# A change to a kernel

A Trainium2 kernel in raw Bass. Each change is traced through the code before it is run; then its result is given, and at the end why.

## The inputs

The reference program's inputs, by name, type and shape:

~~~text
x: float32 [16, 256, 96, 96]
L0_conv_prototypes: float32 [1, 16, 256]
L0_conv_pos_embed: float32 [1, 256, 64, 64]
L0_conv_q_w: float32 [256, 256]
L0_conv_q_b: float32 [256]
L0_conv_k_w: float32 [256, 256]
L0_conv_k_b: float32 [256]
L0_conv_v_w: float32 [256, 256]
L0_conv_v_b: float32 [256]
L0_conv_out_w: float32 [256, 256]
L0_conv_out_b: float32 [256]
L0_conv_dw_w: float32 [256, 1, 3, 3]
L0_conv_bn_g: float32 [256]
L0_conv_bn_b: float32 [256]
L0_conv_bn_mean: float32 [256]
L0_conv_bn_var: float32 [256]
L0_conv_gn_g: float32 [256]
L0_conv_gn_b: float32 [256]
~~~

## The kernel

This version passes the check below.

~~~python
from contextlib import ExitStack
import numpy as np
import concourse.bass as bass
from concourse import mybir
F32 = mybir.dt.float32
F16 = mybir.dt.float16
BF16 = mybir.dt.bfloat16
I32 = mybir.dt.int32
ALU = mybir.AluOpType
ACT = mybir.ActivationFunctionType
AX = mybir.AxisListType.X
B, C, H, W = 16, 256, 96, 96
NP = 16
POS = 64
P = 128
HALVES = C // P
GROUP = C // 8
EPS = 1e-5
ROWS = 32
COLS = 32
BLOCKS = H // ROWS
STRIPS = W // COLS
TILES = HALVES * STRIPS
PIX = ROWS * W
RING = 2 * BLOCKS
PAIRS = B // 2
LAST = B * BLOCKS
UNITS = BLOCKS * HALVES
JT = 4
JROWS = ROWS // JT
SLOT = 2 * NP
TW = W + 4
T2G = 4
PROB_SCALE = 1024.0
WT_SCALE = 256.0
UNSCALE = 1.0 / (PROB_SCALE * WT_SCALE)
PASSES = 2 * 3 + 1
Q_B, K_B, V_B, OUT_B, BN_G, BN_B, BN_MEAN, BN_VAR, GN_G, GN_B = range(10)
def build(nc, x, params, dw, qw, kwT, vwT, owT, protoT, pos, ident, group_mean, out):
    ctx = ExitStack()
    with ctx:
        def sb(name, shape, dt=F32):
            return ctx.enter_context(nc.sbuf_tensor(name, shape, dt))
        def sem(name):
            return ctx.enter_context(nc.semaphore(name))
        ring = sb("ring", [P, RING * HALVES * PIX])
        T = sb("T", [P, 2, ROWS, TW], F16)
        Z = sb("Z", [W, (H + 2) * 2 * SLOT], F16)
        L0 = sb("L0", [P, BLOCKS, JROWS * W])
        Ls = sb("Ls", [P, JROWS * W])
        E = sb("E", [W, ROWS, NP])
        A = sb("A", [W, ROWS, NP])
        G = sb("G", [P, 2, ROWS * COLS])
        junk = sb("junk", [P, PIX], BF16)
        Wt = sb("Wt", [P, HALVES * PASSES, P], F16)
        A32 = sb("A32", [P, HALVES, JT * 32])
        K32 = sb("K32", [P, HALVES, JT * 32])
        idf = sb("idf", [P, P])
        idh = sb("idh", [P, P], F16)
        gmat = sb("gmat", [P, P])
        par = sb("par", [P, 10, HALVES])
        dws = sb("dws", [P, HALVES, 9])
        pT = sb("pT", [P, HALVES, NP])
        vT = sb("vT", [P, HALVES, NP])
        mx = sb("mx", [W, ROWS])
        rs = sb("rs", [W, 2, ROWS])
        ysum = sb("ysum", [P, HALVES, BLOCKS * STRIPS])
        ysq = sb("ysq", [P, HALVES, BLOCKS * 2])
        tot = sb("tot", [P, 2, HALVES])
        gst = sb("gst", [P, 2, HALVES])
        aff = sb("aff", [P, 5, HALVES])
        neghalf = sb("neghalf", [P, HALVES])
        gs = sb("gs", [P, HALVES])
        gb = sb("gb", [P, HALVES])
        osc = sb("osc", [P, HALVES])
        bnw = sb("bnw", [P, 3, HALVES])
        mag = sb("mag", [P, 4, HALVES])
        l0c = sb("l0c", [P, 1])
        SL = HALVES * PIX
        P1 = ring[:, 2 * SL:2 * SL + POS * W].rearrange("p (y x) -> p y x", x=W)
        P0 = ring[:, 3 * SL:3 * SL + POS * POS].rearrange("p (y x) -> p y x", x=POS)
        s6y = ring[:, 3 * SL:3 * SL + POS * W].rearrange("p (y x) -> p y x", x=W)
        posS = ring[:, 4 * SL:4 * SL + HALVES * POS * POS].rearrange("p (h n) -> p h n", h=HALVES)
        s6x = ring[:, 4 * SL:4 * SL + POS * POS].rearrange("p (y x) -> p y x", x=POS)
        s2x = ring[:, 4 * SL + POS * POS:4 * SL + POS * POS * 3 // 2].rearrange("p (y x) -> p y x", x=POS // 2)
        P2 = ring[:, 4 * SL:4 * SL + H * W].rearrange("p (y x) -> p y x", x=W)
        tail = ring[:, 4 * SL + H * W:6 * SL]
        s2y = tail[:, 0:POS // 2 * W].rearrange("p (y x) -> p y x", x=W)
        wS = [tail[:, n * HALVES * C:(n + 1) * HALVES * C].rearrange("p (h n) -> p h n", h=HALVES) for n in range(4)]
        qwS, kwS, vwS, owS = wS
        Wf = G[:, 0, 0:HALVES * PASSES * P // 2].bitcast(F16).rearrange(
            "p (h q s c n) -> p h q s c n", h=HALVES, q=PASSES, s=4, c=2)
        CW = G[:, 1, 0:HALVES * 10 * NP].rearrange("p (h t n) -> p h t n", h=HALVES, n=NP)
        Whi = G[:, 1, 320:480].bitcast(F16).rearrange("p (h t n) -> p h t n", h=HALVES, n=NP)
        Wlo = G[:, 1, 480:640].bitcast(F16).rearrange("p (h t n) -> p h t n", h=HALVES, n=NP)
        conv_ps = ctx.enter_context(nc.psum_tensor("conv_ps", [P, 2, 2, 512], F32))
        out_ps = ctx.enter_context(nc.psum_tensor("out_ps", [P, 2, 512], F32))
        lg_ps = ctx.enter_context(nc.psum_tensor("lg_ps", [P, 512], F32))
        tr_ps = ctx.enter_context(nc.psum_tensor("tr_ps", [P, 512], F32))
        tr16 = tr_ps[:, :].bitcast(F16)
        small_in, weights_in, pos_in = sem("small_in"), sem("weights_in"), sem("pos_in")
        x_in = [sem(f"x_in{k}") for k in range(RING)]
        stored = [sem(f"stored{k}") for k in range(RING * HALVES)]
        pe_setup, vec_setup, act_setup, pool_setup = sem("pe_setup"), sem("vec_setup"), sem("act_setup"), sem("pool_setup")
        vec_step, pool_step = sem("vec_step"), sem("pool_step")
        conv_done, out_done = sem("conv_done"), sem("out_done")
        gelu_done = sem("gelu_done")
        out_added, y_done = sem("out_added"), sem("y_done")
        lg_done, lg_copied = sem("lg_done"), sem("lg_copied")
        t1_done, max_done, sub_done = sem("t1_done"), sem("max_done"), sem("sub_done")
        exp_done, soft_step, probs_ready = sem("exp_done"), sem("soft_step"), sem("probs_ready")
        t2_done, t2_copied = sem("t2_done"), sem("t2_copied")
        sq_done = sem("sq_done")
        tot_done, group_done, group_copied = sem("tot_done"), sem("group_done"), sem("group_copied")
        norm_done = sem("norm_done")
        PE_KV, PE_A, PE_POS, PE_WT = 1, 2, 3, 3 + POS * POS // 512
        VEC_KV, VEC_A, VEC_WF, VEC_WT, VEC_P1, VEC_P2, VEC_L0 = range(1, 8)
        def until(eng, semaphore, value):
            if not isinstance(value, int) or value > 0:
                eng.wait_ge(semaphore, value)
        def halves(k):
            return ring[:, k * SL:(k + 1) * SL].rearrange("p (h y x) -> p h y x", h=HALVES, x=W)
        def passes(eng, body):
            body(0)
            with eng.Fori(1, PAIRS - 1) as i:
                body(i)
            body(PAIRS - 1)
        def fronted(t):
            return not isinstance(t, int) or t < LAST
        block = ctx.enter_context(nc.Block())
        @block.sync
        def _(sp):
            def unit(dram, b, u):
                return dram[b, (u % HALVES) * P:(u % HALVES + 1) * P, (u // HALVES) * ROWS:(u // HALVES + 1) * ROWS, :]\
                    .rearrange("c y x -> c (y x)")
            def place(j, u):
                at = (j * UNITS + u) * PIX
                return ring[:, at:at + PIX]
            def load(b, j, u):
                sp.dma_start(place(j, u), unit(x, b, u)).then_inc(x_in[j * BLOCKS + u // HALVES], 16)
            sp.dma_start(par[:, :, :], params).then_inc(small_in, 16)
            sp.dma_start(pT[:, :, :], protoT.rearrange("(h p) n -> p h n", p=P)).then_inc(small_in, 16)
            for dst, src in ((kwS, kwT), (vwS, vwT), (qwS, qw), (owS, owT)):
                sp.dma_start(dst, src.rearrange("(h p) n -> p h n", p=P)).then_inc(weights_in, 16)
            sp.dma_start(dws[:, :, :], dw).then_inc(small_in, 16)
            sp.dma_start(idf[:, :], ident).then_inc(small_in, 16)
            sp.dma_start(gmat[:, :], group_mean).then_inc(small_in, 16)
            sp.dma_start(posS, pos.rearrange("(h p) n -> p h n", p=P)).then_inc(pos_in, 16)
            for u in range(2 * HALVES):
                load(0, 0, u)
            sp.wait_ge(vec_setup, VEC_P2)
            for u in range(2 * HALVES, UNITS + HALVES):
                load(u // UNITS, u // UNITS, u % UNITS)
            sp.wait_ge(vec_setup, VEC_L0)
            for u in range(HALVES, UNITS):
                load(1, 1, u)
            def store_and_reload(i, j, count, reload):
                for u in range(UNITS + 1):
                    if u < UNITS:
                        until(sp, norm_done, UNITS * (2 * i + j) + u + 1)
                        sp.dma_start(unit(out, 2 * i + j, u), place(j, u)).then_inc(stored[j * UNITS + u], 16)
                    if u and reload:
                        until(sp, stored[j * UNITS + u - 1], 16 * (i + 1))
                        load(2 * i + j + 2, j, u - 1)
            store_and_reload(0, 0, 0, True)
            with sp.Fori(1, PAIRS - 1) as i:
                store_and_reload(i - 1, 1, 0, True)
                store_and_reload(i, 0, 0, True)
            store_and_reload(PAIRS - 2, 1, 0, True)
            store_and_reload(PAIRS - 1, 0, 0, False)
            store_and_reload(PAIRS - 1, 1, 0, False)
            for u in range(RING * HALVES):
                sp.wait_ge(stored[u], 16 * PAIRS)
        @block.gpsimd
        def _(pool):
            nc.gpsimd.memset(K32[:, :, :], 0.0)
            nc.gpsimd.memset(A32[:, :, :], 0.0)
            nc.gpsimd.memset(Wf, 0.0)
            nc.gpsimd.memset(ysq[:, :, :], 0.0)
            nc.gpsimd.memset(neghalf[:, :], -0.5).then_inc(pool_setup, 1)
            nc.gpsimd.memset(Z[:, 0:2 * SLOT], 0.0)
            nc.gpsimd.memset(Z[:, (H + 1) * 2 * SLOT:(H + 2) * 2 * SLOT], 0.0)
            for k in range(2):
                nc.gpsimd.memset(T[:, k, :, 0:2], 0.0)
                nc.gpsimd.memset(T[:, k, :, TW - 2:TW], 0.0)
            pool.wait_ge(small_in, 80)
            nc.gpsimd.tensor_scalar(bnw[:, 0, :], par[:, BN_VAR, :], EPS, None, ALU.add).then_inc(pool_step, 1)
            pool.wait_ge(pool_step, 1)
            pool.wait_ge(pool_setup, 1)
            nc.gpsimd.tensor_tensor(bnw[:, 1, :], bnw[:, 0, :], neghalf[:, :], ALU.pow).then_inc(pool_step, 1)
            pool.wait_ge(pool_step, 2)
            nc.gpsimd.tensor_tensor(bnw[:, 2, :], bnw[:, 1, :], par[:, BN_G, :], ALU.mult).then_inc(pool_setup, 1)
            def normalise(b, j):
                until(pool, group_copied, b + 1)
                mean, msq = gst[:, 0, :], gst[:, 1, :]
                def step(n, inst):
                    pool.drain()
                step(0, nc.gpsimd.tensor_tensor(aff[:, 0, :], mean, mean, ALU.mult))
                step(1, nc.gpsimd.tensor_tensor(aff[:, 0, :], msq, aff[:, 0, :], ALU.subtract))
                step(2, nc.gpsimd.tensor_scalar(aff[:, 0, :], aff[:, 0, :], 0.0, EPS, ALU.max, ALU.add))
                step(3, nc.gpsimd.tensor_tensor(aff[:, 1, :], aff[:, 0, :], neghalf[:, :], ALU.pow))
                step(4, nc.gpsimd.tensor_tensor(aff[:, 2, :], aff[:, 1, :], par[:, GN_G, :], ALU.mult))
                step(5, nc.gpsimd.tensor_tensor(aff[:, 3, :], aff[:, 2, :], mean, ALU.mult))
                step(6, nc.gpsimd.tensor_tensor(aff[:, 4, :], par[:, GN_B, :], aff[:, 3, :], ALU.subtract))
                for u in range(UNITS):
                    h = u % HALVES
                    at_u = ring[:, (j * UNITS + u) * PIX:(j * UNITS + u + 1) * PIX]
                    nc.gpsimd.tensor_scalar(at_u, at_u, aff[:, 2, h:h + 1], aff[:, 4, h:h + 1],
                                            ALU.mult, ALU.add).then_inc(norm_done, 1)
            normalise(0, 0)
            with pool.Fori(1, PAIRS - 1) as i:
                normalise(2 * i - 1, 1)
                normalise(2 * i, 0)
            for b in (B - 3, B - 2, B - 1):
                normalise(b, b % 2)
        @block.tensor
        def _(pe):
            small = conv_ps[:, 0, 0, :]
            pe.wait_ge(small_in, 80)
            pe.wait_ge(weights_in, 64)
            for n, w in enumerate((kwS, vwS)):
                for dh in range(HALVES):
                    for ch in range(HALVES):
                        last = nc.tensor.matmul(small[:, (2 * n + dh) * NP:(2 * n + dh + 1) * NP],
                                                w[:, ch, dh * P:(dh + 1) * P], pT[:, ch, :],
                                                start=ch == 0, stop=ch == HALVES - 1)
            last.then_inc(pe_setup, 1)
            pe.wait_ge(vec_setup, VEC_KV)
            second = conv_ps[:, 0, 1, :]
            for n, (w, r) in enumerate(((qwS, K32), (owS, vT))):
                for ch in range(HALVES):
                    for dh in range(HALVES):
                        nc.tensor.matmul(second[:, (2 * n + ch) * NP:(2 * n + ch + 1) * NP],
                                         w[:, dh, ch * P:(ch + 1) * P], r[:, dh, 0:NP],
                                         start=dh == 0, stop=dh == HALVES - 1)
            for dh in range(HALVES):
                last = nc.tensor.matmul(second[:, 64:65], K32[:, dh, :], par[:, Q_B, dh:dh + 1],
                                        start=dh == 0, stop=dh == HALVES - 1)
            last.then_inc(pe_setup, 1)
            pe.wait_ge(vec_setup, VEC_A)
            pe.wait_ge(pos_in, 16)
            pos_banks = [out_ps[:, 0, :], out_ps[:, 1, :], conv_ps[:, 1, 0, :], conv_ps[:, 1, 1, :]]
            for n in range(POS * POS // 512):
                if n >= 4:
                    pe.wait_ge(act_setup, n - 3)
                for ch in range(HALVES):
                    last = nc.tensor.matmul(pos_banks[n % 4], A32[:, ch, :], posS[:, ch, n * 512:(n + 1) * 512],
                                            start=ch == 0, stop=ch == HALVES - 1)
                last.then_inc(pe_setup, 1)
            pe.wait_ge(vec_setup, VEC_WF)
            for h in range(HALVES):
                turned = conv_ps[:, 0, h, :].bitcast(F16)
                for q in range(PASSES):
                    last = nc.tensor.transpose(turned[:, q * P:(q + 1) * P],
                                               Wf[:, h, q].rearrange("p s c n -> p (s c n)"), idh[:, :])
            last.then_inc(pe_setup, 1)
            def logits(m, k, g):
                if g == 0:
                    pair = (m - k) // RING if isinstance(m, int) else None
                until(pe, x_in[k], x_count(m, k))
                until(pe, sub_done, 2 * m + g)
                xs = halves(k)
                for ch in range(HALVES):
                    for j in range(JT):
                        r0 = j * JROWS + g * (JROWS // 2)
                        last = nc.tensor.matmul(lg_ps[32 * j:32 * j + 32, 0:JROWS // 2 * W], A32[:, ch, 0:32],
                                                xs[:, ch, r0:r0 + JROWS // 2, :],
                                                start=ch == 0, stop=ch == HALVES - 1)
                last.then_inc(lg_done, 1)
            def x_count(m, k):
                return x_of(m, k)
            def x_of(m, k):
                return 32 * ((m - k) // RING + 1) if isinstance(m, int) else m_pair[0] * 32 + 32
            m_pair = [None]
            def turn_logits(m, g):
                until(pe, lg_copied, 2 * m + g + 1)
                for i in range(JROWS // 2):
                    r = g * (JROWS // 2) + i
                    last = nc.tensor.transpose(lg_ps[0:W, i * P:(i + 1) * P], Ls[:, r * W:(r + 1) * W], idf[:, :])
                last.then_inc(t1_done, 1)
            def turn_probs(t, kb, g):
                if g == T2G - 1 and kb < BLOCKS - 1:
                    until(pe, probs_ready, t + 2)
                elif g == 0:
                    until(pe, probs_ready, t + 1)
                until(pe, t2_copied, T2G * t + g)
                for r in range(ROWS // T2G):
                    y = kb * ROWS + g * (ROWS // T2G) + r
                    last = nc.tensor.transpose(tr16[:, r * W:(r + 1) * W],
                                               Z[:, (2 * y + 1) * SLOT:(2 * y + 1) * SLOT + 4 * SLOT], idh[0:W, 0:W])
                last.then_inc(t2_done, 1)
            def group_means(b):
                until(pe, tot_done, 2 * (b + 1))
                nc.tensor.matmul(tr_ps[:, 0:2 * HALVES], gmat[:, :], tot[:, :, :].rearrange("p a h -> p (a h)"),
                                 start=True, stop=True).then_inc(group_done, 1)
            def conv_half(n, h, s, buf, row_half):
                for dx in range(3):
                    for part in range(2):
                        last = nc.tensor.matmul(
                            conv_ps[:, n % 2, row_half, :], Wt[:, h * PASSES + 2 * dx + part, :],
                            T[:, buf, row_half * 16:row_half * 16 + 16, 1 + s * COLS + dx:1 + s * COLS + dx + COLS],
                            start=dx == 0 and part == 0, stop=dx == 2 and part == 1)
                return last
            pe.wait_ge(vec_setup, VEC_L0)
            pe.wait_ge(vec_setup, VEC_WT)
            for m in range(2):
                for g in range(2):
                    logits(m, m, g)
                    turn_logits(m, g)
            pe.wait_ge(pool_setup, 2)
            for g in range(T2G):
                turn_probs(0, 0, g)
            def body(i):
                for k in range(RING):
                    t, kb, m, mk = RING * i + k, k % BLOCKS, RING * i + k + 2, (k + 2) % RING
                    m_pair[0] = i + (k + 2) // RING
                    for n in range(TILES):
                        h, s = divmod(n, STRIPS)
                        at = TILES * t + n
                        if n == 0:
                            until(pe, t2_copied, T2G * (t + 1))
                        until(pe, gelu_done, at - 1)
                        conv_half(n, h, s, k % 2, 0)
                        if n == 0 and fronted(m):
                            logits(m, mk, 0)
                        if n == 1 and fronted(m):
                            turn_logits(m, 0)
                        if n == 1 and kb == 0 and not (isinstance(t, int) and t == 0):
                            until(pe, t2_copied, T2G * (t + 1) + 1)
                            group_means(2 * i + k // BLOCKS - 1)
                        conv_half(n, h, s, k % 2, 1).then_inc(conv_done, 1)
                        until(pe, out_added, at)
                        for row_half in range(2):
                            last = nc.tensor.matmul(
                                out_ps[:, row_half, :], Wt[:, h * PASSES + PASSES - 1, :],
                                T[:, k % 2, row_half * 16:row_half * 16 + 16, 2 + s * COLS:2 + s * COLS + COLS],
                                start=True, stop=True)
                        last.then_inc(out_done, 1)
                        if n == 1 and fronted(m):
                            logits(m, mk, 1)
                        if n == 2 and fronted(m):
                            turn_logits(m, 1)
                        if fronted(t + 1):
                            if n < 3:
                                if n == 1 and kb == 0 and not (isinstance(t, int) and t == 0):
                                    until(pe, group_copied, 2 * i + k // BLOCKS)
                                turn_probs(t + 1, (k + 1) % BLOCKS, n)
                            if n == 4:
                                turn_probs(t + 1, (k + 1) % BLOCKS, 3)
            passes(pe, body)
            group_means(B - 1)
        @block.scalar
        def _(act):
            pos_banks = [out_ps[:, 0, :], out_ps[:, 1, :], conv_ps[:, 1, 0, :], conv_ps[:, 1, 1, :]]
            for n in range(POS * POS // 512):
                act.wait_ge(pe_setup, PE_POS + n)
                nc.scalar.activation(P0[:, n * 8:(n + 1) * 8, :].rearrange("p y x -> p (y x)"), pos_banks[n % 4],
                                     ACT.Copy).then_inc(act_setup, 1)
            act.wait_ge(vec_setup, VEC_L0)
            act.wait_ge(pool_setup, 2)
            def exponent(m):
                act.wait_ge(sub_done, 2 * m + 2)
                nc.scalar.activation(E[:, :, :], E[:, :, :], ACT.Exp).then_inc(exp_done, 1)
            def copy_probs(t, buf, g):
                if g == 0:
                    until(act, out_done, TILES * (t - 1))
                act.wait_ge(t2_done, T2G * t + g + 1)
                nc.scalar.activation(T[:, buf, g * 8:(g + 1) * 8, 2:2 + W],
                                     tr16[:, 0:8 * W].rearrange("p (y x) -> p y x", x=W), ACT.Copy)\
                    .then_inc(t2_copied, 1)
            def square(k, h, c0, c1, slot, count, before):
                act.wait_ge(y_done, count)
                until(act, sq_done, before)
                src = halves(k)[:, h, :, c0:c1]
                nc.scalar.activation(junk[:, 0:ROWS * (c1 - c0)].rearrange("p (y x) -> p y x", y=ROWS), src, ACT.Square,
                                     accum_out=ysq[:, h, (k % BLOCKS) * 2 + slot:(k % BLOCKS) * 2 + slot + 1])\
                    .then_inc(sq_done, 1)
            exponent(0)
            exponent(1)
            for g in range(T2G):
                copy_probs(0, 0, g)
            def body(i):
                for k in range(RING):
                    t = RING * i + k
                    for n in range(TILES):
                        h, s = divmod(n, STRIPS)
                        at = TILES * t + n
                        if n == 0 and not (isinstance(t, int) and t == 0):
                            square((k - 1) % RING, 1, 2 * COLS, W, 1, TILES * t, 3 * t - 1)
                        if n == 3 and fronted(t + 2):
                            exponent(t + 2)
                        act.wait_ge(conv_done, at + 1)
                        until(act, y_done, at - 1)
                        nc.scalar.activation(G[:, n % 2, :], conv_ps[:, n % 2, :, :].rearrange("p a b -> p (a b)"),
                                             ACT.Gelu, bias=gb[:, h:h + 1], scale=gs[:, h:h + 1])\
                            .then_inc(gelu_done, 1)
                        if fronted(t + 1):
                            if n < 3:
                                copy_probs(t + 1, (k + 1) % 2, n)
                            if n == 5:
                                copy_probs(t + 1, (k + 1) % 2, 3)
                        if n == 4:
                            square(k, 0, 0, W, 0, TILES * t + 3, 3 * t)
                        if n == 5:
                            square(k, 1, 0, 2 * COLS, 0, TILES * t + 5, 3 * t + 1)
            passes(act, body)
            square(RING - 1, 1, 2 * COLS, W, 1, TILES * LAST, 3 * LAST - 1)
        @block.vector
        def _(dve):
            count = [0]
            def step(inst):
                count[0] += 1
                inst.then_inc(vec_step, 1)
                dve.wait_ge(vec_step, count[0])
            small = conv_ps[:, 0, 0, :]
            second = conv_ps[:, 0, 1, :]
            dve.wait_ge(small_in, 80)
            dve.wait_ge(pool_setup, 1)
            nc.vector.tensor_copy(idh[:, :], idf[:, :])
            dve.wait_ge(pe_setup, PE_KV)
            for dh in range(HALVES):
                nc.vector.tensor_scalar(K32[:, dh, :].rearrange("p (j n) -> p j n", n=32)[:, :, 0:NP],
                                        small[:, dh * NP:(dh + 1) * NP].unsqueeze(1).to_broadcast([P, JT, NP]),
                                        par[:, K_B, dh:dh + 1], C ** -0.5, ALU.add, ALU.mult)
                last = nc.vector.tensor_scalar(vT[:, dh, :], small[:, (2 + dh) * NP:(3 + dh) * NP],
                                               par[:, V_B, dh:dh + 1], None, ALU.add)
            last.then_inc(vec_setup, 1)
            dve.wait_ge(pe_setup, PE_A)
            for ch in range(HALVES):
                last = nc.vector.tensor_copy(A32[:, ch, :].rearrange("p (j n) -> p j n", n=32)[:, :, 0:NP],
                                             second[:, ch * NP:(ch + 1) * NP].unsqueeze(1).to_broadcast([P, JT, NP]))
            last.then_inc(vec_setup, 1)
            nc.vector.tensor_copy(l0c[:, :], second[:, 64:65])
            for h in range(HALVES):
                last = nc.vector.tensor_scalar(CW[:, h, 9, :], second[:, (2 + h) * NP:(3 + h) * NP],
                                               par[:, OUT_B, h:h + 1], None, ALU.add)
            step(last)
            for h in range(HALVES):
                last = nc.vector.tensor_tensor(CW[:, h, 0:9, :], CW[:, h, 9:10, :].to_broadcast([P, 9, NP]),
                                               dws[:, h, :].unsqueeze(2).to_broadcast([P, 9, NP]), ALU.mult)
            step(last)
            nc.vector.tensor_reduce(mag[:, 0, :], CW[:, :, 0:9, :].rearrange("p h t n -> p h (t n)"), AX, ALU.max,
                                    apply_absolute_value=True)
            step(nc.vector.tensor_reduce(mag[:, 1, :], CW[:, :, 9, :], AX, ALU.max, apply_absolute_value=True))
            step(nc.vector.tensor_scalar(mag[:, 0:2, :], mag[:, 0:2, :], 1e-30, None, ALU.max))
            step(nc.vector.tensor_scalar(mag[:, 0:2, :].bitcast(I32), mag[:, 0:2, :].bitcast(I32), 0x7F800000, None,
                                         ALU.bitwise_and))
            step(nc.vector.reciprocal(mag[:, 2:4, :], mag[:, 0:2, :]))
            for h in range(HALVES):
                nc.vector.tensor_scalar(CW[:, h, 0:9, :], CW[:, h, 0:9, :], mag[:, 2, h:h + 1], WT_SCALE,
                                        ALU.mult, ALU.mult)
                last = nc.vector.tensor_scalar(CW[:, h, 9, :], CW[:, h, 9, :], mag[:, 3, h:h + 1], WT_SCALE,
                                               ALU.mult, ALU.mult)
            step(last)
            step(nc.vector.tensor_copy(Whi, CW))
            step(nc.vector.tensor_tensor(Wlo, CW, Whi, ALU.subtract))
            for h in range(HALVES):
                def fill(q, slot, src, tap):
                    return nc.vector.tensor_copy(Wf[:, h, q, slot], src[:, h, tap:tap + 1, :].to_broadcast([P, 2, NP]))
                for dx in range(3):
                    fill(2 * dx, 0, Whi, dx)
                    fill(2 * dx, 1, Whi, 3 + dx)
                    fill(2 * dx, 2, Wlo, 3 + dx)
                    fill(2 * dx, 3, Whi, 6 + dx)
                    fill(2 * dx + 1, 0, Wlo, dx)
                    fill(2 * dx + 1, 3, Wlo, 6 + dx)
                fill(PASSES - 1, 1, Whi, 9)
                last = fill(PASSES - 1, 2, Wlo, 9)
            last.then_inc(vec_setup, 1)
            dve.wait_ge(pool_setup, 2)
            step(nc.vector.tensor_tensor(gb[:, :], par[:, BN_MEAN, :], bnw[:, 2, :], ALU.mult))
            nc.vector.tensor_tensor(gb[:, :], par[:, BN_B, :], gb[:, :], ALU.subtract)
            step(nc.vector.tensor_tensor(gs[:, :], mag[:, 0, :], bnw[:, 2, :], ALU.mult))
            nc.vector.tensor_scalar(gs[:, :], gs[:, :], UNSCALE, None, ALU.mult)
            nc.vector.tensor_scalar(osc[:, :], mag[:, 1, :], UNSCALE, None, ALU.mult)
            dve.wait_ge(pe_setup, PE_WT)
            for h in range(HALVES):
                last = nc.vector.tensor_copy(Wt[:, h * PASSES:(h + 1) * PASSES, :].rearrange("p q c -> p (q c)"),
                                             conv_ps[:, 0, h, :].bitcast(F16)[:, 0:PASSES * P])
            last.then_inc(vec_setup, 1)
            def resize(dst, src, sixth, half, at):
                m = POS // 2
                def mix(o, whole, part, by):
                    return nc.vector.scalar_tensor_tensor(out=o, in0=whole, scalar=by, in1=part, op0=ALU.mult, op1=ALU.add)
                nc.vector.tensor_scalar(sixth, src, 1.0 / 6.0, None, ALU.mult)
                nc.vector.tensor_copy(at(dst, 0, 1), at(src, 0, 1))
                nc.vector.tensor_copy(at(dst, 3 * m - 1, 3 * m), at(src, 2 * m - 1, 2 * m))
                step(nc.vector.tensor_scalar(half, at(src, 1, 2 * m, 2), 0.5, None, ALU.mult))
                mix(at(dst, 3, 3 * m, 3), at(src, 2, 2 * m, 2), at(sixth, 1, 2 * m - 1, 2), 5.0 / 6.0)
                mix(at(dst, 1, 3 * m, 3), at(src, 0, 2 * m, 2), half, 0.5)
                return mix(at(dst, 2, 3 * m - 1, 3), at(src, 1, 2 * m - 1, 2), at(sixth, 2, 2 * m, 2), 5.0 / 6.0)
            def cols(a, lo, hi, by=1):
                return a[:, :, lo:hi:by]
            def rows(a, lo, hi, by=1):
                return a[:, lo:hi:by, :]
            dve.wait_ge(act_setup, POS * POS // 512)
            resize(P1, P0, s6x, s2x, cols).then_inc(vec_setup, 1)
            dve.wait_ge(vec_setup, VEC_P1)
            resize(P2, P1, s6y, s2y, rows).then_inc(vec_setup, 1)
            dve.wait_ge(vec_setup, VEC_P2)
            for kb in range(BLOCKS):
                for j in range(JT):
                    r0 = kb * ROWS + j * JROWS
                    last = nc.vector.tensor_scalar(L0[32 * j:32 * j + 32, kb, :],
                                                   P2[32 * j:32 * j + 32, r0:r0 + JROWS, :].rearrange("p y x -> p (y x)"),
                                                   l0c[32 * j:32 * j + 32, :], None, ALU.add)
            last.then_inc(vec_setup, 1)
            dve.wait_ge(vec_setup, VEC_L0)
            HALF = JROWS // 2 * W
            def add_l0(m, kb, g):
                dve.wait_ge(lg_done, 2 * m + g + 1)
                until(dve, t1_done, 2 * m + g - 1)
                nc.vector.tensor_tensor(Ls[:, g * HALF:(g + 1) * HALF], lg_ps[:, 0:HALF],
                                        L0[:, kb, g * HALF:(g + 1) * HALF], ALU.add).then_inc(lg_copied, 1)
            def subtract_max(m, g):
                dve.wait_ge(t1_done, 2 * m + g + 1)
                lg = lg_ps[0:W, :].rearrange("x (i j n) -> x i j n", i=JROWS // 2, n=32)[:, :, :, 0:NP]
                most = mx[:, g * 16:(g + 1) * 16].rearrange("x (i j) -> x i j", j=JT)
                nc.vector.tensor_reduce(most, lg, AX, ALU.max).then_inc(max_done, 1)
                dve.wait_ge(max_done, 2 * m + g + 1)
                dst = E[:, :, :].rearrange("x (j i) n -> x i j n", i=JROWS)[:, g * 4:(g + 1) * 4]
                nc.vector.tensor_tensor(dst, lg, most.unsqueeze(3).to_broadcast([W, JROWS // 2, JT, NP]),
                                        ALU.subtract).then_inc(sub_done, 1)
            SOFT = 5
            def softmax(m, kb):
                at = SOFT * m
                def chain(n, inst):
                    inst.then_inc(soft_step, 1)
                    dve.wait_ge(soft_step, at + n + 1)
                dve.wait_ge(exp_done, m + 1)
                chain(0, nc.vector.tensor_reduce(rs[:, 0, :], E[:, :, :], AX, ALU.add))
                chain(1, nc.vector.reciprocal(rs[:, 1, :], rs[:, 0, :]))
                chain(2, nc.vector.scalar_tensor_tensor(out=A[:, :, :], in0=E[:, :, :], scalar=PROB_SCALE,
                                                        in1=rs[:, 1, :].unsqueeze(2).to_broadcast([W, ROWS, NP]),
                                                        op0=ALU.mult, op1=ALU.mult))
                r0 = 1 + kb * ROWS
                z = Z[:, r0 * 2 * SLOT:(r0 + ROWS) * 2 * SLOT].rearrange("x (y d c n) -> x y d c n", d=2, c=2, n=NP)
                until(dve, t2_done, T2G * (m - 2))
                chain(3, nc.vector.tensor_copy(z[:, :, 0, 0, :], A[:, :, :]))
                chain(4, nc.vector.tensor_tensor(z[:, :, 0, 1, :], A[:, :, :], z[:, :, 0, 0, :], ALU.subtract))
                zz = Z[:, r0 * 2 * SLOT:(r0 + ROWS) * 2 * SLOT].rearrange("x (y d n) -> x y d n", d=2, n=SLOT)
                nc.vector.tensor_copy(zz[:, :, 1, :], zz[:, :, 0, :]).then_inc(probs_ready, 1)
            def add_out(k, n, at):
                h, s = divmod(n, STRIPS)
                dve.wait_ge(out_done, at + 1)
                v = halves(k)[:, h, :, s * COLS:(s + 1) * COLS]
                nc.vector.scalar_tensor_tensor(out=v, in0=out_ps[:, :, :].rearrange("p a (y x) -> p (a y) x", x=COLS),
                                               scalar=osc[:, h:h + 1], in1=v, op0=ALU.mult, op1=ALU.add)\
                    .then_inc(out_added, 1)
            def add_gelu(k, n, at):
                h, s = divmod(n, STRIPS)
                dve.wait_ge(gelu_done, at + 1)
                dve.wait_ge(out_added, at + 1)
                v = halves(k)[:, h, :, s * COLS:(s + 1) * COLS]
                c = (k % BLOCKS) * STRIPS + s
                nc.vector.scalar_tensor_tensor(out=v, in0=G[:, n % 2, :].rearrange("p (y x) -> p y x", x=COLS), scalar=1.0,
                                               in1=v, op0=ALU.mult, op1=ALU.add, accum_out=ysum[:, h, c:c + 1])\
                    .then_inc(y_done, 1)
            def sum_image(t, b):
                dve.wait_ge(sq_done, 3 * t)
                dve.wait_ge(y_done, TILES * t)
                nc.vector.tensor_reduce(tot[:, 0, :], ysum[:, :, :], AX, ALU.add).then_inc(tot_done, 1)
                nc.vector.tensor_reduce(tot[:, 1, :], ysq[:, :, :], AX, ALU.add).then_inc(tot_done, 1)
                dve.wait_ge(tot_done, 2 * (b + 1))
            def take_means(b):
                dve.wait_ge(group_done, b + 1)
                until(dve, norm_done, UNITS * (b - 1) + 1)
                nc.vector.tensor_copy(gst[:, :, :].rearrange("p a h -> p (a h)"), tr_ps[:, 0:2 * HALVES])\
                    .then_inc(group_copied, 1)
            for m in range(2):
                for g in range(2):
                    add_l0(m, m, g)
                    subtract_max(m, g)
                softmax(m, m)
            def body(i):
                for k in range(RING):
                    t, m = RING * i + k, RING * i + k + 2
                    mb = (k + 2) % BLOCKS
                    b = 2 * i + k // BLOCKS - 1
                    image_ended = k % BLOCKS == 0 and not (isinstance(t, int) and t == 0)
                    for n in range(TILES):
                        at = TILES * t + n
                        if n == 1 and image_ended:
                            sum_image(t, b)
                        if not (n == 0 and isinstance(t, int) and t == 0):
                            add_gelu((k - (n == 0)) % RING, (n - 1) % TILES, at - 1)
                        if fronted(m):
                            if n == 0:
                                add_l0(m, mb, 0)
                            if n == 1:
                                subtract_max(m, 0)
                            if n == 2:
                                add_l0(m, mb, 1)
                            if n == 3:
                                subtract_max(m, 1)
                            if n == 4:
                                softmax(m, mb)
                        if n == 1 and image_ended:
                            take_means(b)
                        add_out(k, n, at)
            passes(dve, body)
            add_gelu(RING - 1, TILES - 1, TILES * LAST - 1)
            sum_image(LAST, B - 1)
            take_means(B - 1)
def kernel(**inputs):
    import concourse.bacc as bacc
    from concourse.bass_utils import run_bass_kernel_spmd
    a = {k.removeprefix("L0_conv_"): np.asarray(v) for k, v in inputs.items()}
    vectors = np.stack([a[n] for n in ("q_b", "k_b", "v_b", "out_b", "bn_g", "bn_b", "bn_mean", "bn_var", "gn_g", "gn_b")])
    same_group = np.kron(np.eye(P // GROUP), np.ones((GROUP, GROUP)))
    arrays = {
        "x": a["x"],
        "params": vectors.reshape(10, HALVES, P).transpose(2, 0, 1),
        "dw": a["dw_w"].reshape(HALVES, P, 9).transpose(1, 0, 2),
        "qw": a["q_w"],
        "kwT": a["k_w"].T,
        "vwT": a["v_w"].T,
        "owT": a["out_w"].T,
        "protoT": a["prototypes"][0].T,
        "pos": a["pos_embed"].reshape(C, POS * POS),
        "ident": np.eye(P, dtype=np.float32),
        "group_mean": (same_group / (GROUP * H * W)).astype(np.float32),
    }
    arrays = {f"in_{k}": np.ascontiguousarray(v) for k, v in arrays.items()}
    nc = bacc.Bacc("TRN2", target_bir_lowering=False, num_devices=1)
    args = [nc.dram_tensor(k, v.shape, mybir.dt.from_np(v.dtype), kind="ExternalInput").ap() for k, v in arrays.items()]
    out = nc.dram_tensor("out", (B, C, H, W), F32, kind="ExternalOutput").ap()
    build(nc, *args, out)
    r = run_bass_kernel_spmd(nc, [arrays], core_ids=[0])
    return r.results[0]["out"]
~~~

## The check

Each version is built for the chip and then run in the instruction-level simulator with its race detector on. The run must end, and the outputs must be finite and agree with the reference within bounds. A version can fail by a data race, a semaphore race, a deadlock, NaN or inf, wrong values, a read of memory that it has not written, or a refusal by the build. The simulator fills memory that was never written with NaN and refuses most reads of bytes that still belong to an earlier tile.

## Change 1, to the kernel above

~~~diff
--- before.py
+++ after.py
@@ -314,20 +314,20 @@
                 for k in range(RING):
                     t, kb, m, mk = RING * i + k, k % BLOCKS, RING * i + k + 2, (k + 2) % RING
                     m_pair[0] = i + (k + 2) // RING
+                    image_ended = kb == 0 and not (isinstance(t, int) and t == 0)
                     for n in range(TILES):
                         h, s = divmod(n, STRIPS)
                         at = TILES * t + n
                         if n == 0:
-                            until(pe, t2_copied, T2G * (t + 1))
+                            until(pe, t2_copied, T2G * t + 2)
                         until(pe, gelu_done, at - 1)
                         conv_half(n, h, s, k % 2, 0)
                         if n == 0 and fronted(m):
                             logits(m, mk, 0)
                         if n == 1 and fronted(m):
                             turn_logits(m, 0)
-                        if n == 1 and kb == 0 and not (isinstance(t, int) and t == 0):
-                            until(pe, t2_copied, T2G * (t + 1) + 1)
-                            group_means(2 * i + k // BLOCKS - 1)
+                        if n == 0:
+                            until(pe, t2_copied, T2G * (t + 1))
                         conv_half(n, h, s, k % 2, 1).then_inc(conv_done, 1)
                         until(pe, out_added, at)
                         for row_half in range(2):
@@ -340,12 +340,14 @@
                             logits(m, mk, 1)
                         if n == 2 and fronted(m):
                             turn_logits(m, 1)
+                        if n == 0 and image_ended:
+                            group_means(2 * i + k // BLOCKS - 1)
                         if fronted(t + 1):
                             if n < 3:
-                                if n == 1 and kb == 0 and not (isinstance(t, int) and t == 0):
+                                if n == 0 and image_ended:
                                     until(pe, group_copied, 2 * i + k // BLOCKS)
                                 turn_probs(t + 1, (k + 1) % BLOCKS, n)
-                            if n == 4:
+                            if n == 5:
                                 turn_probs(t + 1, (k + 1) % BLOCKS, 3)
             passes(pe, body)
             group_means(B - 1)
@@ -580,8 +582,8 @@
                     image_ended = k % BLOCKS == 0 and not (isinstance(t, int) and t == 0)
                     for n in range(TILES):
                         at = TILES * t + n
-                        if n == 1 and image_ended:
-                            sum_image(t, b)
+                        if n == 4 and fronted(m):
+                            softmax(m, mb)
                         if not (n == 0 and isinstance(t, int) and t == 0):
                             add_gelu((k - (n == 0)) % RING, (n - 1) % TILES, at - 1)
                         if fronted(m):
@@ -593,8 +595,8 @@
                                 add_l0(m, mb, 1)
                             if n == 3:
                                 subtract_max(m, 1)
-                            if n == 4:
-                                softmax(m, mb)
+                        if n == 0 and image_ended:
+                            sum_image(t, b)
                         if n == 1 and image_ended:
                             take_means(b)
                         add_out(k, n, at)
~~~

### Trace

1. Hunks in order.
- PE `body`, top: adds the Python flag `image_ended`. The n == 0 wait on `t2_copied` drops from `T2G * (t + 1)` to `T2G * t + 2`, which gates reads of `T`. The n == 1 `group_means` (writes `tr_ps`, increments `group_done`) and its wait go. A wait `t2_copied >= T2G * (t + 1)` is added before the second `conv_half` of n == 0.
- PE `body`, bottom: `group_means` now follows the output matmuls and `logits(m, mk, 0)` of n == 0. The `group_copied` wait moves from n == 1 to n == 0, before `turn_probs(t+1, ., 0)`. `turn_probs(t+1, ., 3)` moves from n == 4 to n == 5.
- Vector `body`, top: `softmax(m, mb)` (`rs`, `A`, `Z`, `probs_ready`) now precedes `add_gelu` at n == 4. `sum_image` leaves n == 1.
- Vector `body`, bottom: `sum_image` (`tot`, `tot_done`) runs at n == 0 after `add_gelu` and `add_l0`. `take_means` stays at n == 1.

2. Is the weaker wait on `t2_copied` enough for the first half? `conv_half(..., 0)` reads `T[:, buf, 0:16, ...]`. `copy_probs` with g = 0 and 1 writes rows 0-7 and 8-15. For t = 0 the wait is 2, for t = 3 it is 14, for t = 47 it is 190, each meaning groups 0 and 1 of that t. Rows 16-31 are read only after 4, 16 or 192. Vertical taps come from the 128 partitions, not from neighbouring rows of `T`. Both reads are covered.

3. Does the move of group 3 to n == 5 starve a consumer? `turn_probs(t+1, kb', 3)` waits `probs_ready >= t + 3` when kb' < 2, which `softmax(t+2)` supplies at vector n == 4. The scalar engine issues `copy_probs(t+1, ., 3)` after the GELU of n == 5, whose `conv_done` precedes the transposes on PE. PE next needs that copy at n == 0 of t+1, for the second half. At t = 0: `t2_done` reaches 8, `t2_copied` reaches 8, and t = 1 waits for 6 and then 8. The chain has no cycle.

4. Can the earlier `softmax` read or overwrite too soon? It waits `exp_done >= m + 1`. The exponent sits before the scalar engine's GELU of n == 3 and needs `sub_done >= 2m + 2`, given by `subtract_max(m, 1)` at vector n == 3. At t = 0, m = 2: `sub_done` is 6 and `exp_done` is 3. It overwrites the `Z` block of t - 1, whose last row is also read by `turn_probs(t, ., 0)`. Those transposes precede on PE the matmuls of t. The vector engine has waited `out_done >= 6t + 4` in `add_out` at n == 3. The Trainium skill's TensorE page states that matmuls complete in program order, and a PE transpose is such a matmul, so the readers are finished.

5. Does `sum_image` at n == 0 have its inputs? At t = 3, k = 3, b = 0 it waits `sq_done >= 9` and `y_done >= 18`. `add_gelu` just before it makes `y_done` 18. The scalar engine's n == 0 `square` waits for 18, then raises `sq_done` from 8 to 9. `tot_done` becomes 2 and the wait for 2 passes. The next write to `ysum` is at n == 1, after the reduction; the next to `ysq` is at n == 4. `add_l0(5, 2, 0)` before it waits `lg_done >= 11`, and PE issues `logits(5, 5, 0)` right after the first half of n == 0, so this does not block.

6. Is bank `tr_ps` free for `group_means(0)` in its new place? PE has already passed `t2_copied >= 16` at n == 0, so all four copies of t = 3 have been read out. The matmul waits `tot_done >= 2` and is met by step 5. `group_done` becomes 1. The removed wait was for copy 17, which belongs to a transpose now issued afterwards, so its removal leaves no reader exposed.

7. Who satisfies the moved wait on `group_copied`? PE at t = 3, n == 0 runs `until(pe, group_copied, 2 * i + k // BLOCKS)`, with value 0 + 1 = 1. The only increment is in `take_means`, which the vector engine issues at n == 1 under `if n == 1 and image_ended:`.

What does the vector engine do before that? First, `add_out(3, 0, 18)` waits `out_done >= 19`, which PE has given. At n == 1, `add_gelu(3, 0, 18)` waits `gelu_done >= 19`. That GELU needs `conv_done >= 19`, given, and `y_done >= 17`, given. Then comes `if fronted(m): ... if n == 1: subtract_max(m, 0)`, with m = 5.

`subtract_max(5, 0)` begins with `dve.wait_ge(t1_done, 2 * m + g + 1)`, value 11. The increments of `t1_done` so far are two for each m = 0..4, that is 10. The eleventh is from `turn_logits(5, 0)`.

8. Where is `turn_logits(5, 0)` on PE? It is under `if n == 1 and fronted(m): turn_logits(m, 0)`, after the first `conv_half` of n == 1. PE is still at n == 0, held on `group_copied >= 1`. Thus PE waits for `take_means(0)`, which is queued behind `subtract_max(5, 0)`, which waits for `turn_logits(5, 0)`, which is queued behind PE's wait.

Could another increment break the cycle? `then_inc(t1_done, 1)` occurs only in `turn_logits`, and `then_inc(group_copied, 1)` only in `take_means`. `fronted(5)` is true since 5 < 48. Before the change, PE ran `turn_logits(m, 0)` at n == 1 ahead of the wait on `group_copied`, so the same vector order was harmless. The cycle closes at t = 3, in the unrolled `body(0)`.

9. Remaining places. At t = 0, 1 and 2 `image_ended` is false on both engines, so the cycle is absent there. For the last image start t = 45, m = 47 is still fronted, so the same cycle would recur. The tail `group_means(B - 1)` and `take_means(B - 1)` have no logits between them. No new operand or shape appears; `tr_ps` is still written by TensorE and read by ScalarE and VectorE, and the stop comes before its reuse after the means.

10. Weighing. Steps 2 to 6 close with explicit waits and reveal no race before t = 3. The wait cycle of steps 7 and 8 depends on no timing, since each link is program order on one queue or a semaphore with a single source. The forecast is that the kernel stops for ever at the first image boundary, with PE on `group_copied >= 1` and the vector engine on `t1_done >= 11`.

Verdict before the run: it deadlocks (chance of passing: 2 in 100).

### Result

The version deadlocked.

~~~text
DeadlockException: Deadlock detected!
simulate(): machine quiescent with 11 timeline(s) still parked — deadlock:
  Core 0: PE waits for DVE, DVE waits for PE.
  The program has branches, so an instruction said to be still to come may never run.
  Core 0: PE is stuck at I-1199 (EventSemaphore, just before kernel.py:289): group_copied (Sem145) is 0 and must be >= 1. DVE I-5083 (TensorCopy, kernel.py:570) would add 1, but comes 2 instructions after I-5079, where DVE is stuck; 5 more instructions would add to it.
  Core 0: DVE is stuck at I-5079 (TensorReduce, kernel.py:521): t1_done (Sem134) is 10 and must be >= 11. PE I-1219 (Matmult, kernel.py:279) would add 1, but comes 18 instructions after I-1199, where PE is stuck; 25 more instructions would add to it.
  Core 0: ACT is stuck at I-3933 (Activation, kernel.py:370): t2_done (Sem140) is 16 and must be >= 17. PE I-1207 (Matmult, kernel.py:289) would add 1, but comes 8 instructions after I-1199, where PE is stuck; 55 more instructions would add to it.
  Core 0: SP is stuck at I-77
~~~

## Trying a fix

Steps 7 and 8 found this cycle. PE I-1199 holds on `group_copied`, 0 of 1; DVE I-5079, in `subtract_max`, holds on `t1_done`, 10 of 11; DVE I-5083 comes too late. `take_means` must follow `sum_image` at n == 0, keeping the means early and `tr_ps` guarded.

~~~diff
--- before.py
+++ after.py
@@ -598,5 +598,5 @@
                         if n == 0 and image_ended:
                             sum_image(t, b)
-                        if n == 1 and image_ended:
+                        if n == 0 and image_ended:
                             take_means(b)
                         add_out(k, n, at)
~~~

At t = 3 PE reaches `group_means(0)` needing only `out_added >= 18` and `tot_done >= 2`, both given before `take_means`, so the new wait on `group_done` closes no cycle. `group_copied` then frees PE for the transposes. Normalisation may start sooner, but `y_done >= 18` and `sq_done >= 9` already cover the image's other users. The remaining risk is a second fault beyond t = 3, from the half-wise `T` wait or the moved `softmax`; their counts hold on recounting. Chance of passing: 88 in 100.

The patched version passed the check.

The run passed, so the cycle is gone and no second fault shows; the patched version was not run on a chip. The patch cures the fault but gives up DVE running `add_out` of n == 0 before waiting on `group_done`. "must follow" is too strong: by the code, `take_means` ahead of `subtract_max` at n == 1 also cuts it (not run). "needing only" omits `gelu_done` >= 17, `t2_copied` >= 16, `x_in[5]` and `sub_done` >= 10, all supplied earlier.

## Why change 1 failed

The rule comes from the code: each engine meets its waits in program order, so a wait must not stand ahead of an instruction that its own signaller needs before its increment. In the first kernel the wait on the copied means stood after `turn_logits(m, 0)`, which kept the order safe.

A chip would hang too: the Trainium skill's page on debugging hangs lists an unsatisfiable set of semaphore waits as a cause, and no timing satisfies PE's wait on `group_copied` together with DVE's wait on `t1_done`.

The trace in hindsight. The forecast was right, and step 8 decided it, with step 7 supplying the first link. One step is too broad: step 4 says of the `Z` block of t - 1, "whose last row is also read by `turn_probs(t, ., 0)`". With kb = 0, as at t = 3, group 0 starts at y = 0 and reads from slot 1 of `Z`, in the zeroed border, so block 2 is not read; the claim holds for kb = 1 and 2. The failing run stopped at t = 3 and could not test steps 2 to 6 beyond that point. The patched version ran to the end with the race detector on and keeps the waits and moves of steps 2 to 6, which supports their conclusions.

To carry over. When a cross-engine wait is moved earlier, list every wait that the signalling engine meets before its increment, and check that none is fed, directly or through another engine, by an instruction now queued behind the moved wait.
